# A change to a kernel

A Trainium2 kernel in Tile. Each change is traced through the code before it is run; then its result is given, and at the end why.

## The inputs

From the reference program:

~~~python
kernel_name = 'mk_seq_postln_d2_jaxref_r4_8a5948'
~~~

The reference program's inputs, by name, type and shape:

~~~text
L0_attn_x: float32 [4, 1024, 256]
L0_attn_Wq: float32 [256, 256]
L0_attn_Wk: float32 [256, 256]
L0_attn_Wv: float32 [256, 512]
L0_attn_Wg: float32 [256, 512]
L0_attn_Wgk1: float32 [256, 16]
L0_attn_Wgk2: float32 [16, 256]
L0_attn_bgk2: float32 [256]
L0_attn_Wo: float32 [512, 256]
L0_attn_rms_w: float32 [128]
L0_ffn_ln_gamma: float32 [256]
L0_ffn_ln_beta: float32 [256]
L0_ffn_router_w: float32 [8, 256]
L0_ffn_gate_up_w: float32 [8, 1536, 256]
L0_ffn_down_w: float32 [8, 256, 768]
L0_ffn_shared_gate_up_w: float32 [512, 256]
L0_ffn_shared_down_w: float32 [256, 256]
L1_attn_Wq: float32 [512, 256]
L1_attn_bq: float32 [512]
L1_attn_Wk: float32 [512, 256]
L1_attn_bk: float32 [512]
L1_attn_Wv: float32 [256, 256]
L1_attn_bv: float32 [256]
L1_attn_Wo: float32 [256, 256]
L1_attn_bo: float32 [256]
L1_attn_head_norm_w: float32 [16, 16]
L1_attn_lq1: float32 [16, 16]
L1_attn_lk1: float32 [16, 16]
L1_attn_lq2: float32 [16, 16]
L1_attn_lk2: float32 [16, 16]
L1_ffn_Wr: float32 [256, 8]
L1_ffn_Wi: float32 [8, 256, 256]
L1_ffn_Wo: float32 [8, 256, 256]
~~~

## The kernel

This version passes the check below. Parts that the changes do not touch are left out, as marked.

~~~python
from contextlib import ExitStack
from itertools import zip_longest
import numpy as np
import concourse.bass as bass
import concourse.tile as tile
from concourse import mybir
from concourse.bass import ts
from concourse.masks import make_causal_mask, make_identity
from concourse._compat import with_exitstack
F32 = mybir.dt.float32
AF = mybir.ActivationFunctionType
ALU = mybir.AluOpType
AX = mybir.AxisListType
PSUM = bass.MemoryType.PSUM
P = 128
D = 256
DC = D // P
S = 1024
NT = S // P
E = 8
GH, GV, CH = 4, 512, 64
# ... lines 22 to 24 left out
AH, HD = 16, 16
LAMBDA_INIT = 0.2
SL = 32
VW = HD + 1
class Ctx:
    def __init__(self, tc, const, xres):
        self.tc, self.nc = tc, tc.nc
        self.const, self.xres = const, xres
# ... lines 33 to 42 left out
def layernorm(c, pool, out, src, eps=1e-5):
    nc = c.nc
    st = pool.tile([P, 6], F32, tag="ln_st", name="ln_st")
# ... lines 46 to 50 left out
def bc(ap, axis, n):
    a = ap.unsqueeze(axis)
    shape = list(a.shape)
    shape[axis] = n
    return a.to_broadcast(shape)
def top2(c, pool, logits, n):
    nc = c.nc
    def new(shape, name):
        return pool.tile(shape, F32, tag=name, name=name)
# ... lines 60 to 70 left out
    def first(src, k):
# ... lines 72 to 75 left out
        rk = new([P, n, E], f"t_rk{k}")
# ... lines 77 to 87 left out
def layer0_attention(c, B, x, xT, wq, wk, wv, wg, wgk1, wgk2a, wo, rms_w, router):
    tc, nc, ident = c.tc, c.nc, c.ident
    NG = 4
    GT = NG * P
    with ExitStack() as es:
        wp = es.enter_context(tc.tile_pool(name="a0_w", bufs=1))
        io = es.enter_context(tc.tile_pool(name="a0_io", bufs=2))
        gp = es.enter_context(tc.tile_pool(name="a0_g", bufs=2))
        sp = es.enter_context(tc.tile_pool(name="a0_s", bufs=2))
        st = es.enter_context(tc.tile_pool(name="a0_st", bufs=4))
        ps = es.enter_context(tc.tile_pool(name="a0_ps", bufs=2, space=PSUM))
        ps1 = es.enter_context(tc.tile_pool(name="a0_ps1", bufs=1, space=PSUM))
# ... lines 100 to 109 left out
        wv_s = weight(wv, GV, "wv_s")
        wo_s = wp.tile([P, GH, D], F32)
# ... lines 112 to 148 left out
        for grp in range(B * S // GT):
# ... lines 150 to 189 left out
            for pr in range(2):
                bp = ps1.tile([P, NG, P], F32, tag="bp", name="bp")
# ... lines 192 to 207 left out
                rp = ps1.tile([P, 2, D], F32, tag="bp", name="rp")
# ... lines 209 to 217 left out
            for tt in range(NG):
                vp = ps.tile([P, GV], F32, tag="proj", name="vp")
                rows(vp, wv_s, 0, GV, tt)
                nc.scalar.copy(v[:, tt, :], vp)
            for tt in range(NG):
# ... lines 223 to 236 left out
                before = []
                for ch in range(2):
# ... lines 239 to 245 left out
                    last = tt * P + ch * CH + CH - 1
# ... lines 247 to 270 left out
                sq = sp.tile([P, GH, P], F32, bufs=1)
                nc.scalar.activation(sq, op.rearrange("p (h f) -> p h f", h=GH), AF.Square)
                ss = st.tile([P, GH], F32)
# ... lines 274 to 281 left out
                tp = ps1.tile([P, GH, P], F32, tag="tp", name="tp")
# ... lines 283 to 286 left out
                yp = ps1.tile([P, D], F32, tag="tp", name="yp")
# ... lines 288 to 293 left out
        for _ in ahead:
            pass
def transposed(c, ps, tag, src):
    tp = ps.tile([P, DC, P], F32, tag=tag, name="tp")
    for d in range(DC):
        c.nc.tensor.transpose(tp[:, d, :], src[:, ts(d, P)], c.ident)
    return tp
class Router:
    def __init__(self, c, es, B, gamma, beta, rwT, sguT, sdT):
        tc, nc = c.tc, c.nc
        T = B * S
        TT = T // P
        U32 = mybir.dt.uint32
        kp = es.enter_context(tc.tile_pool(name="r0_k", bufs=1))
        st = es.enter_context(tc.tile_pool(name="r0_st", bufs=4))
        self.es2 = ExitStack()
        wp = self.es2.enter_context(tc.tile_pool(name="r0_w", bufs=1, side="right"))
        sp = self.es2.enter_context(tc.tile_pool(name="r0_s", bufs=1, side="right"))
# ... lines 312 to 332 left out
        at = wp.tile([P, 2, TT], F32)
# ... lines 334 to 337 left out
        def shared(b, h, pg, pu, py):
# ... lines 339 to 349 left out
            for i in range(HB // P):
                acc = c.xres[b * NT + h * (HB // P) + i]
                yp = py[0].tile([P, D], F32, tag=py[1], name="yp")
# ... lines 353 to 355 left out
        def route(b, py, pg, pu):
            lg = sp.tile([P, NT, E], F32, tag="lgs", name="lgs")
            xns = []
            for i in range(NT):
                h, k = divmod(i, HB // P)
# ... lines 361 to 364 left out
                xns.append(xn)
                layernorm(c, st, xn, c.xres[b * NT + i])
                yield
                tp = transposed(c, py[0], py[1], xn)
                for d in range(DC):
                    nc.vector.tensor_scalar(
                        nT[:, d, ts(k, P)], tp[:, d, :], gb[:, 0, d : d + 1], gb[:, 1, d : d + 1],
                        ALU.mult, ALU.add,
                    )
                yield
                lp = py[0].tile([P, E], F32, tag=py[1], name="lg")
                mm(nc, lp, [(nT[:, d, ts(k, P)], rw[:, d, :]) for d in range(DC)])
                nc.scalar.copy(lg[:, i, :], lp)
                yield
                if k == HB // P - 1 and b < B - 2:
                    yield from shared(b, h, pg, pu, py)
            _, oh1, oh2, v1, v2 = top2(c, sp, lg, NT)
            yield
            bs = ts(b, NT)
            nc.vector.tensor_copy(ohs[:, 0, bs, :], oh1)
            nc.vector.tensor_copy(ohs[:, 1, bs, :], oh2)
            d2 = sp.tile([P, NT], F32)
            nc.vector.tensor_tensor(d2, v2, v1, ALU.subtract)
            nc.scalar.activation(d2, d2, AF.Exp)
            g1 = sp.tile([P, NT], F32)
            nc.vector.tensor_scalar(g1, d2, 1.0, None, ALU.add)
            nc.vector.reciprocal(gates[:, 0, bs], g1)
            nc.vector.tensor_tensor(gates[:, 1, bs], d2, gates[:, 0, bs], ALU.mult)
            oh = sp.tile([P, NT, E], F32)
            nc.vector.tensor_tensor(oh, oh1, oh2, ALU.add)
# ... lines 395 to 397 left out
            for i in range(b * NT, b * NT + NT):
                nc.vector.tensor_tensor(free[:, i + 1, :], nt[:, 1, i - b * NT, :], free[:, i, :], ALU.add)
            row = sp.tile([P, NT, E], F32)
            nc.vector.tensor_tensor(row, nt[:, 0], free[:, bs, :], ALU.add)
            for k, o in enumerate((oh1, oh2)):
                r = sp.tile([P, NT, E], F32, tag=f"r{k}", name=f"r{k}")
                nc.vector.tensor_tensor(r, row, o, ALU.mult)
                nc.vector.tensor_reduce(at[:, k, bs], r, AX.X, ALU.add)
            ri = sp.tile([P, 2, NT], U32)
            nc.vector.tensor_copy(ri, at[:, :, bs])
            for i in range(NT):
                for k in range(2):
                    s = nc.gpsimd.indirect_dma_start(
                        rows, bass.IndirectOffsetOnAxis(ap=ri[:, k, i : i + 1], axis=0), xns[i], None
                    )
                    for o in sent:
                        tc.declare_no_dep(s.ins, o.ins, reason="no two tokens have the same row")
                    sent.append(s)
                yield
        self.kp, self.st, self.gb = kp, st, gb
        self.ohs, self.gates, self.at, self.free, self.iEW = ohs, gates, at, free, iEW
        self.route, self.shared = route, shared
def layer0_ffn(c, es0, B, r, wpk):
    tc, nc = c.tc, c.nc
    T = B * S
    TT = T // P
    RB = 256
    NB = 2 * T // RB + E - 1
    NJ = RB // P
    U32 = mybir.dt.uint32
    W1 = DC * 2 * FF
    st0 = r.st
    yp0 = es0.enter_context(tc.tile_pool(name="f0_yt", bufs=3, reuse_waits="tile"))
    ohs, gates, at, free, iEW, gb, rows = r.ohs, r.gates, r.at, r.free, r.iEW, r.gb, r.rows
    with ExitStack() as es:
        wp = es.enter_context(tc.tile_pool(name="f0_w", bufs=1, reuse_waits="tile"))
        ep = es.enter_context(tc.tile_pool(name="f0_e", bufs=2, reuse_waits="tile"))
        sp = es.enter_context(tc.tile_pool(name="f0_s", bufs=3, reuse_waits="tile"))
        pt = es.enter_context(tc.tile_pool(name="f0_pt", bufs=2, space=PSUM, reuse_waits="tile"))
        pg = es.enter_context(tc.tile_pool(name="f0_pg", bufs=2, space=PSUM, reuse_waits="tile"))
        pu = es.enter_context(tc.tile_pool(name="f0_pu", bufs=2, space=PSUM, reuse_waits="tile"))
        py = es.enter_context(tc.tile_pool(name="f0_py", bufs=2, space=PSUM, reuse_waits="tile"))
        outs = tc.dram_tile([NB * RB, D], F32, name="f0_outs")
        def count(shape, pattern, base, mult):
            k = wp.tile(shape, F32, name=f"n{len(consts)}", tag=f"n{len(consts)}")
            nc.gpsimd.iota(k, pattern=pattern, base=base, channel_multiplier=mult, allow_small_or_imprecise_dtypes=True)
            consts.append(k)
# ... lines 445 to 452 left out
        rest = (
            step for b in range(B - 2, B) for h in range(2) for step in r.shared(b, h, ps[1], ps[2], ps[0])
        )
        for k, _ in enumerate(r.route(B - 1, *ps)):
            if k > 3 * NT and k % 2:
                next(rest, None)
# ... lines 459 to 462 left out
        first = wp.tile([P, E + 1], F32)
        nc.vector.memset(first, 0.0)
        nb = wp.tile([P, E], F32)
        nc.vector.tensor_reduce(nb, more, AX.X, ALU.add)
        for e in range(E):
            nc.vector.tensor_tensor(first[:, e + 1 : e + 2], first[:, e : e + 1], nb[:, e : e + 1], ALU.add)
        of = wp.tile([P, NB, E], F32)
        lt = wp.tile([P, NB, E], F32)
        nc.vector.tensor_tensor(of, bc(iNB, 2, E), bc(first[:, 0:E], 1, NB), ALU.is_ge)
        nc.vector.tensor_tensor(lt, bc(iNB, 2, E), bc(first[:, 1 : E + 1], 1, NB), ALU.is_lt)
        nc.vector.tensor_tensor(of, of, lt, ALU.mult)
        def pick(v, name):
            nc.vector.tensor_tensor(lt, of, bc(v, 1, NB), ALU.mult)
            r = wp.tile([P, NB], F32, tag=name, name=name)
            nc.vector.tensor_reduce(r, lt, AX.X, ALU.add)
# ... lines 478 to 480 left out
        nc.vector.tensor_scalar(ex, ex, float(P), iP, ALU.mult, ALU.add)
        nc.vector.tensor_copy(wi, ex)
        off = wp.tile([P, E], F32)
        nc.vector.scalar_tensor_tensor(off, first[:, 0:E], -float(RB), iEW, ALU.mult, ALU.add)
        end = wp.tile([P, E], F32)
        nc.vector.tensor_scalar(end, free[:, TT, :], -1.0, None, ALU.add)
        start = pick(off, "start")
        nc.vector.scalar_tensor_tensor(start, iNB, float(RB), start, ALU.mult, ALU.add)
        last = pick(end, "last")
        xf = wp.tile([P, NB, NJ], F32)
        nc.vector.tensor_tensor(xf, bc(start, 2, NJ), bc(iJ, 1, NB), ALU.add)
        nc.vector.tensor_tensor(xf, xf, bc(last, 2, NJ), ALU.min)
        xi = wp.tile([P, NB, NJ], U32)
        nc.vector.tensor_copy(xi, xf)
        for _ in rest:
            pass
# ... lines 497 to 500 left out
        nc.vector.tensor_reduce(less, of2, AX.X, ALU.add)
        nc.vector.tensor_tensor(less, at, less, ALU.subtract)
        yi = r.kp.tile([P, 2, TT], U32, name="yi", tag="yi")
        nc.vector.tensor_copy(yi, less)
        def rows_of(i):
            w = ep.tile([P, W1 + NF * D], F32, tag="w", name="w")
            nc.gpsimd.indirect_dma_start(w, None, wpk, bass.IndirectOffsetOnAxis(ap=wi[:, i : i + 1], axis=0))
            tp = pt.tile([P, DC, NJ, P], F32, tag="t", name="tx")
            for j in range(NJ):
                x = sp.tile([P, D], F32, tag="xg", name="xg", bufs=4)
                nc.gpsimd.indirect_dma_start(
                    x, None, rows, bass.IndirectOffsetOnAxis(ap=xi[:, i, j : j + 1], axis=0)
                )
                for d in range(DC):
                    nc.tensor.transpose(tp[:, d, j, :], x[:, ts(d, P)], c.ident)
            nT = sp.tile([P, DC, RB], F32, tag="nTb", name="nTb", bufs=2)
            for d in range(DC):
                nc.vector.tensor_scalar(
                    nT[:, d, :], tp[:, d].rearrange("p j q -> p (j q)"), gb[:, 0, d : d + 1],
                    gb[:, 1, d : d + 1], ALU.mult, ALU.add,
# ... lines 521 to 523 left out
        for i in range(NB):
            w1, w2, nT = ahead
            hT = sp.tile([P, NF, RB], F32, tag="hT", name="hT", bufs=2)
            for f in range(0, NF, 2):
                gps = pg.tile([P, 2, RB], F32, tag="g", name="gpb")
                ups = pu.tile([P, 2, RB], F32, tag="u", name="upb")
                for k in range(2):
                    mm(nc, gps[:, k, :], [(w1[:, d, ts(f + k, P)], nT[:, d, :]) for d in range(DC)])
                for k in range(2):
                    mm(nc, ups[:, k, :], [(w1[:, d, ts(NF + f + k, P)], nT[:, d, :]) for d in range(DC)])
                sg = sp.tile([P, 2, RB], F32, tag="sg", name="sgb")
                nc.scalar.activation(sg, gps, AF.Silu)
                nc.vector.tensor_tensor(hT[:, f : f + 2, :], ups, sg, ALU.mult)
            if i + 1 < NB:
                ahead = rows_of(i + 1)
            yp = py.tile([P, NJ, D], F32, tag="y", name="ypb")
            for j in range(NJ):
                mm(nc, yp[:, j, :], [(hT[:, f, ts(j, P)], w2[:, f, :]) for f in range(NF)])
# ... lines 542 to 571 stand in the diff
        nc.sync.dma_start(wv_s, wvT.rearrange("(c p) f -> p c f", p=P))
        wo_s = wp.tile([P, DC, D], F32)
        nc.sync.dma_start(wo_s, woT.rearrange("(c p) f -> p c f", p=P))
        hw = wp.tile([P, DC], F32)
        nc.sync.dma_start(hw, hnw.rearrange("(c p) -> p c", p=P), allow_slow_non_contiguous=True)
        for d in range(DC):
            nc.vector.tensor_scalar(
                wo_s[:, d, :], wo_s[:, d, :], hw[:, d : d + 1], 1.0 - LAMBDA_INIT, ALU.mult, ALU.mult
            )
        bqk_b = wp.tile([P, 2, 512], F32)
        nc.sync.dma_start(bqk_b, bqk.partition_broadcast(P))
        bv_b = wp.tile([P, D], F32)
        nc.sync.dma_start(bv_b, bv.partition_broadcast(P))
        bo_b = wp.tile([P, D], F32)
        nc.sync.dma_start(bo_b, bo.partition_broadcast(P))
        tr = wp.tile([P, NT, 2, 3, 8], F32)
        nc.sync.dma_start(tr, trig.rearrange("(t p) u k f -> p t u k f", p=P))
        lam = wp.tile([P, AH, 2], F32)
        nc.vector.memset(lam, 1.0)
        ls = wp.tile([P, 2, AH], F32)
        with tc.tile_pool(name="a1_l", bufs=1, reuse_waits="tile") as lpool:
            lq = lpool.tile([P, 4, AH, HD], F32)
            nc.sync.dma_start(lq, lqk.partition_broadcast(P))
            lp = lpool.tile([P, 2, AH, HD], F32)
            nc.vector.tensor_tensor(lp[:, 0], lq[:, 0], lq[:, 1], ALU.mult)
            nc.vector.tensor_tensor(lp[:, 1], lq[:, 2], lq[:, 3], ALU.mult)
            nc.vector.tensor_reduce(ls, lp, AX.X, ALU.add)
        nc.scalar.activation(ls, ls, AF.Exp)
        ld = wp.tile([P, AH], F32)
        nc.vector.tensor_tensor(ld, ls[:, 1, :], ls[:, 0, :], ALU.subtract)
        nc.vector.tensor_scalar(lam[:, :, 1], ld, LAMBDA_INIT, None, ALU.subtract)
        BF = mybir.dt.bfloat16
        maskneg = wp.tile([P, 4, P], BF)
        ident16 = wp.tile([P, P], BF)
        with tc.tile_pool(name="a1_k", bufs=1, reuse_waits="tile") as kp:
            mask32 = kp.tile([P, P], F32)
# ... lines 608 to 617 stand in the diff
            nc.gpsimd.memset(w, 0.0)
            nc.gpsimd.memset(w[:, 1, :, HD : HD + 1], 1.0)
            qks.append(w)
        for i in range(2):
            va = wp.tile([P, NT, UH * VW + SL - VW], F32, tag=f"va{i}", name=f"va{i}")
            nc.gpsimd.memset(va, 1.0)
            vas.append(va)
# ... lines 625 to 666 stand in the diff
                for h in range(2):
                    turner.tensor_tensor(
                        r2[:, :, :, h, :], qk[:, :, :, 1 - h, :], bc(tr[:, i, :, 1 + h, :], 2, NS), ALU.mult
# ... lines 670 to 759 stand in the diff
                for j, q0 in parts:
                    if j >= qc * NQ:
                        nc.gpsimd.affine_select(
                            out=e[:, :, at : at + P], in_=e[:, :, at : at + P],
                            pattern=[[0, 2], [1, P]], compare_op=ALU.is_ge, fill=0.0,
# ... lines 765 to 785 stand in the diff
                rl = st.tile([P, NQ, 4], F32, tag="rl", name="rl")
                nc.vector.reciprocal(rl, tp[:, :, :, HD])
                h0 = hh * UH + 2 * g
                nc.vector.tensor_tensor(
                    rl, rl, bc(lam[:, h0 : h0 + 2, :].rearrange("p h k -> p (h k)"), 1, NQ), ALU.mult
                )
                on = sp.tile([P, NQ, 4, HD], F32, tag="on", name="on")
# ... lines 793 to 878 stand in the diff
    with ExitStack() as es:
        wp = es.enter_context(tc.tile_pool(name="f1_w", bufs=1, reuse_waits="tile"))
        lp = es.enter_context(tc.tile_pool(name="f1_l", bufs=2, reuse_waits="tile"))
        sp = es.enter_context(tc.tile_pool(name="f1_s", bufs=3, reuse_waits="tile"))
        st = es.enter_context(tc.tile_pool(name="f1_st", bufs=4, reuse_waits="tile"))
        pt = es.enter_context(tc.tile_pool(name="f1_pt", bufs=2, space=PSUM, reuse_waits="tile"))
        pl = es.enter_context(tc.tile_pool(name="f1_pl", bufs=1, space=PSUM, reuse_waits="tile"))
        py = es.enter_context(tc.tile_pool(name="f1_py", bufs=5, space=PSUM, reuse_waits="tile"))
        rw = wp.tile([P, DC, E], F32)
        nc.sync.dma_start(rw, wr.rearrange("(c p) e -> p c e", p=P))
        ws = [wp.tile([P, DC, EC, D], F32, tag=f"w{i}", name=f"w{i}") for i in range(E // EC)]
        for e in range(E):
            a = lp.tile([P, DC, D], F32, tag="wi", name="wi")
            nc.sync.dma_start(a, wiT[e].rearrange("(c p) f -> p c f", p=P))
            b = lp.tile([P, DC, D], F32, tag="wo", name="wo")
            nc.sync.dma_start(b, wo[e].rearrange("(c p) f -> p c f", p=P))
            wps = py.tile([P, DC, D], F32, tag="yp", name="wps")
            for d in range(DC):
                mm(nc, wps[:, d, :], [(a[:, h, ts(d, P)], b[:, h, :]) for h in range(DC)])
            nc.scalar.copy(ws[e // EC][:, :, e % EC, :], wps)
        xTs = [wp.tile([P, DC, P], F32, tag=f"xT{t}", name=f"xT{t}") for t in range(B * NT)]
        combs = []
        def route(b):
            lg = pl.tile([P, NT, E], F32, tag="lg", name="lg")
            for i in range(NT):
                t = b * NT + i
                tp = transposed(c, pt, "tp", c.xres[t])
                nc.scalar.copy(xTs[t], tp)
                mm(nc, lg[:, i, :], [(xTs[t][:, d, :], rw[:, d, :]) for d in range(DC)])
                yield
            pr, oh1, oh2, _, _ = top2(c, sp, lg, NT)
            oh = sp.tile([P, NT, E], F32)
            nc.vector.tensor_tensor(oh, oh1, oh2, ALU.add)
            comb = wp.tile([P, NT, E], F32, tag=f"comb{b}", name=f"comb{b}")
            nc.vector.tensor_tensor(comb, pr, oh, ALU.mult)
            combs.append(comb)
        def mix(t):
            acc, comb = c.xres[t], combs[t // NT]
            for j in range(E // EC):
                yp = py.tile([P, EC, D], F32, tag="yp", name="yp")
                mm(nc, yp, [(xTs[t][:, d, :], ws[j][:, d]) for d in range(DC)])
                for k in range(EC):
                    e = j * EC + k
                    nc.vector.scalar_tensor_tensor(
                        acc, yp[:, k, :], comb[:, t % NT, e : e + 1], acc, ALU.mult, ALU.add
                    )
            y = sp.tile([P, D], F32)
            layernorm(c, st, y, acc)
            nc.sync.dma_start(out[ts(t, P), :], y)
        for _ in route(0):
            pass
        for b in range(B):
            ahead = route(b + 1) if b + 1 < B else iter(())
            for i in range(NT):
                mix(b * NT + i)
                next(ahead, None)
            for _ in ahead:
                pass
@with_exitstack
def kernel_body(ctx, tc, a, out, phases=(0, 1, 2, 3)):
    nc = tc.nc
    T = a["x"].shape[0]
    B = T // S
    const = ctx.enter_context(tc.tile_pool(name="const", bufs=1))
    xpool = ctx.enter_context(tc.tile_pool(name="xres", bufs=1))
    xres = [xpool.tile([P, D], F32, tag=f"x{t}", name=f"x{t}") for t in range(T // P)]
    c = Ctx(tc, const, xres)
    c.ident = const.tile([P, P], F32, name="ident", tag="ident")
    make_identity(nc, c.ident)
    c.neghalf = const.tile([P, 1], F32, name="neghalf", tag="neghalf")
    nc.vector.memset(c.neghalf, -0.5)
    c.rev = const.tile([P, E], F32, name="rev", tag="rev")
    for e in range(E):
        nc.vector.memset(c.rev[:, e : e + 1], float(E - e))
    router = Router(c, ctx, B, a["m_gamma"], a["m_beta"], a["m_rwT"], a["m_sguT"], a["m_sdT"])
    if 0 in phases:
        layer0_attention(
            c, B, a["x"], a["xT"], a["g_wq"], a["g_wk"], a["g_wv"], a["g_wg"], a["g_wgk1"], a["g_wgk2"],
            a["g_wo"], a["g_rms"], router,
        )
# ... lines 959 to 972 stand in the diff
        for t in range(T // P):
            nc.sync.dma_start(out[ts(t, P), :], xres[t])
def rope_table():
    half = HD // 2
    inv = (np.float32(1.0) / np.float32(10000.0) ** (np.arange(half, dtype=np.float32) / np.float32(half)))
    ang = np.arange(S, dtype=np.float32)[:, None] * inv.astype(np.float32)[None, :]
    cos, sin = np.cos(ang), np.sin(ang)
    k = np.stack([cos, -sin, sin], axis=1)
    return np.ascontiguousarray(np.stack([k * np.float32(HD**-0.5), k], axis=1).astype(np.float32))
def experts(gu, dn):
    gu = gu.reshape(E, DC, P, 2 * FF).transpose(0, 2, 1, 3).reshape(E * P, -1)
    dn = dn.reshape(E, NF, P, D).transpose(0, 2, 1, 3).reshape(E * P, -1)
    return np.concatenate([gu, dn], axis=1)
def layouts(i):
    def t(w):
        return np.swapaxes(np.asarray(w), -1, -2)
    x = np.asarray(i["L0_attn_x"]).reshape(-1, D)
    wq, wk = np.asarray(i["L1_attn_Wq"]), np.asarray(i["L1_attn_Wk"])
    bq, bk = np.asarray(i["L1_attn_bq"]), np.asarray(i["L1_attn_bk"])
    wqk = np.concatenate([wq.reshape(2, 256, D), wk.reshape(2, 256, D)], axis=1)
    bqk = np.concatenate([bq.reshape(2, 256), bk.reshape(2, 256)], axis=1)
    got = {
        "x": x,
        "xT": t(x),
# ... lines 997 to 1010 left out
        "d_wqkT": wqk.transpose(2, 0, 1),
        "d_bqk": bqk,
        "d_wvT": t(i["L1_attn_Wv"]),
        "d_bv": i["L1_attn_bv"],
        "d_woT": t(i["L1_attn_Wo"]),
        "d_bo": i["L1_attn_bo"],
        "d_hnw": np.asarray(i["L1_attn_head_norm_w"]).reshape(-1),
        "d_lqk": np.stack([np.asarray(i[f"L1_attn_{n}"]) for n in ("lq1", "lk1", "lq2", "lk2")]),
        "d_trig": rope_table(),
# ... lines 1020 to 1023 left out
    return {n: np.ascontiguousarray(np.asarray(v)) for n, v in got.items()}
def build(arrays, phases=(0, 1, 2, 3)):
    import concourse.bacc as bacc
    nc = bacc.Bacc("TRN2", target_bir_lowering=False, num_devices=1)
    aps = {
        n: nc.dram_tensor(f"in_{n}", v.shape, mybir.dt.from_np(v.dtype), kind="ExternalInput").ap()
        for n, v in arrays.items()
    }
    out = nc.dram_tensor("out_x", arrays["x"].shape, F32, kind="ExternalOutput").ap()
# ... lines 1033 to 1035 left out
def kernel(**inputs):
    from concourse.bass_utils import run_bass_kernel_spmd
    arrays = layouts(inputs)
    nc = build(arrays)
    r = run_bass_kernel_spmd(nc, [{f"in_{n}": v for n, v in arrays.items()}], core_ids=[0])
    return r.results[0]["out_x"].reshape(np.asarray(inputs["L0_attn_x"]).shape)
~~~

## The check

Each version is built for the chip and then run in the instruction-level simulator with its race detector on. The run must end, and the outputs must be finite and agree with the reference within bounds. A version can fail by a data race, a semaphore race, a deadlock, NaN or inf, wrong values, a read of memory that it has not written, or a refusal by the build. The simulator fills memory that was never written with NaN and refuses most reads of bytes that still belong to an earlier tile. Tile gives a tile its slot at its first write; tiles of one tag take their slots in the order in which the code first writes them, while other ready work may be reordered; a deadlock over slots is found when the kernel is built.

## Change 1, to the kernel above

~~~diff
--- before.py
+++ after.py
@@ -542,30 +542,34 @@
             y = sp.tile([P, NJ, D], F32, tag="yb", name="yb")
             nc.scalar.copy(y, yp)
             nc.sync.dma_start(outs[ts(i, RB), :].rearrange("(j p) d -> p j d", p=P), y)
-    def combine(t):
+    def combine(t, after=None):
         acc = c.xres[t]
         for k in range(2):
             y = yp0.tile([P, D], F32, tag="yt", name="yt")
-            nc.gpsimd.indirect_dma_start(
+            f = nc.gpsimd.indirect_dma_start(
                 y, None, outs, bass.IndirectOffsetOnAxis(ap=yi[:, k, t : t + 1], axis=0)
             )
+            if after is not None:
+                tc.add_manual_dep(
+                    f.ins, after.ins.name, mybir.DependencyInfo(mybir.DependencyClass.NoSync, mybir.DependencyReason.DATA),
+                    reason="not before it is wanted",
+                )
             nc.vector.scalar_tensor_tensor(acc, y, gates[:, k, t : t + 1], acc, ALU.mult, ALU.add)
         layernorm(c, st0, acc, acc)
     return combine
-def layer1_attention(c, B, wqkT, bqk, wvT, bv, woT, bo, hnw, lqk, trig, combine):
-    tc, nc, ident = c.tc, c.nc, c.ident
+class Layer1Attention:
     UH = AH // 2
     NG = UH // 2
     NS = 2 * UH
     QC = 512
     NQ = QC // P
-    LAG = 1
-    BIG = 3.0e38
-    with ExitStack() as es:
+    STEPS = 20
+    LAG = STEPS + 2
+    def __init__(self, c, es, wqkT, bqk, wvT, bv, woT, bo, hnw, lqk, trig):
+        tc, nc, ident = c.tc, c.nc, c.ident
+        UH, NS = self.UH, self.NS
+        BIG = 3.0e38
         wp = es.enter_context(tc.tile_pool(name="a1_w", bufs=1, reuse_waits="tile"))
-        pp = es.enter_context(tc.tile_pool(name="a1_p", bufs=3, space=PSUM, reuse_waits="tile"))
-        po = es.enter_context(tc.tile_pool(name="a1_o", bufs=1, space=PSUM, reuse_waits="tile"))
-        pm = es.enter_context(tc.tile_pool(name="a1_m", bufs=1, space=PSUM, reuse_waits="tile"))
         wqk_s = wp.tile([P, DC, 2, 512], F32)
         nc.sync.dma_start(wqk_s, wqkT.rearrange("(c p) u f -> p c u f", p=P))
         wv_s = wp.tile([P, DC, D], F32)
@@ -608,10 +612,6 @@
             make_causal_mask(nc, mask32, mask_val=-1e30)
             nc.vector.tensor_copy(maskneg, bc(mask32, 1, 4))
             nc.vector.tensor_copy(ident16, ident)
-        bp = es.enter_context(tc.tile_pool(name="a1_b", bufs=2, reuse_waits="tile"))
-        sp = es.enter_context(tc.tile_pool(name="a1_s", bufs=2, reuse_waits="tile"))
-        ee = es.enter_context(tc.tile_pool(name="a1_e", bufs=4, reuse_waits="tile"))
-        st = es.enter_context(tc.tile_pool(name="a1_st", bufs=4, reuse_waits="tile"))
         qks, vas, tops = [], [], []
         for i in range(2):
             w = wp.tile([P, 2, NS, SL], F32, tag=f"qks{i}", name=f"qks{i}")
@@ -625,42 +625,57 @@
             top = wp.tile([P, 4, NT, 8], F32, tag=f"top{i}", name=f"top{i}")
             nc.gpsimd.memset(top, BIG)
             tops.append(top)
-        turn = 0
+        self.wqk_s, self.wv_s, self.wo_s, self.bqk_b, self.bv_b, self.bo_b = wqk_s, wv_s, wo_s, bqk_b, bv_b, bo_b
+        self.tr, self.lam, self.maskneg, self.ident16 = tr, lam, maskneg, ident16
+        self.qks, self.vas, self.tops = qks, vas, tops
+    def run(self, c, B, combine):
+        tc = c.tc
+        with ExitStack() as es:
+            self.pp = es.enter_context(tc.tile_pool(name="a1_p", bufs=3, space=PSUM, reuse_waits="tile"))
+            self.po = es.enter_context(tc.tile_pool(name="a1_o", bufs=1, space=PSUM, reuse_waits="tile"))
+            self.pm = es.enter_context(tc.tile_pool(name="a1_m", bufs=1, space=PSUM, reuse_waits="tile"))
+            self.bp = es.enter_context(tc.tile_pool(name="a1_b", bufs=2, reuse_waits="tile"))
+            self.sp = es.enter_context(tc.tile_pool(name="a1_s", bufs=2, reuse_waits="tile"))
+            self.ee = es.enter_context(tc.tile_pool(name="a1_e", bufs=4, reuse_waits="tile"))
+            self.st = es.enter_context(tc.tile_pool(name="a1_st", bufs=4, reuse_waits="tile"))
+            for i in range(NT):
+                combine(i)
+            with tc.manual_schedule(engines={mybir.EngineType.PE}):
+                self.steps(c, B, combine)
+    def steps(self, c, B, combine):
+        tc, nc, ident = c.tc, c.nc, c.ident
+        UH, NG, NS, QC, NQ = self.UH, self.NG, self.NS, self.QC, self.NQ
+        pp, po, pm, bp, sp, ee, st = self.pp, self.po, self.pm, self.bp, self.sp, self.ee, self.st
+        wqk_s, wv_s, wo_s, bqk_b, bv_b, bo_b = self.wqk_s, self.wv_s, self.wo_s, self.bqk_b, self.bv_b, self.bo_b
+        tr, lam, maskneg, ident16 = self.tr, self.lam, self.maskneg, self.ident16
         xTs, o, kTs, qTs = {}, {}, {}, {}
         def work(u, name):
             if u == 0:
                 return pp.tile([P, 2, QC], F32, tag="sc", name=name)[:, 0, :]
             return pm.tile([P, QC], F32, tag="m", name=name)
-        def load_x(b, i):
-            if i == 0:
-                xTs[b] = bp.tile([P, DC, S], F32, tag="xT", name="xT", bufs=1)
-            tp = work(2 * b, "tp")[:, 0:D].rearrange("p (d q) -> p d q", d=DC)
-            for d in range(DC):
-                nc.tensor.transpose(tp[:, d, :], c.xres[b * NT + i][:, ts(d, P)], ident)
-            nc.scalar.copy(xTs[b][:, :, ts(i, P)], tp)
-        def to_slots(u, out, src):
-            tp = work(u, "tps").rearrange("p (g q) -> p g q", g=NG)
-            for g in range(NG):
-                nc.tensor.transpose(tp[:, g, :], src[:, 4 * g : 4 * g + 4, :], ident)
-            nc.scalar.copy(out, tp)
         def prepare(u):
-            nonlocal turn
             b, hh = divmod(u, 2)
             kT = kTs[u] = bp.tile([P, NG, S], F32, tag="kT", name="kT")
             qT = qTs[u] = bp.tile([P, NG, S], F32, tag="qT", name="qT")
-            va = vas[u % 2]
-            for i in range(NT):
-                if hh == 0:
-                    load_x(b, i)
-                    yield
-                elif b + 1 < B:
-                    combine(b * NT + NT + i)
-                xT = xTs[b]
-                w = qks[turn]
-                turn = (turn + 1) % 2
+            va = self.vas[u % 2]
+            if hh == 0:
+                xTs[b] = bp.tile([P, DC, S], F32, tag="xT", name="xT", bufs=1)
+            xT = xTs[b]
+            def inputs(tp, i):
+                v = tp.rearrange("p (d q) -> p d q", d=DC)
+                for d in range(DC):
+                    nc.tensor.transpose(v[:, d, :], c.xres[b * NT + i][:, ts(d, P)], ident)
+                nc.scalar.copy(xT[:, :, ts(i, P)], v)
+            def to_slots(out, src):
+                tp = work(u, "tps").rearrange("p (g q) -> p g q", g=NG)
+                for g in range(NG):
+                    nc.tensor.transpose(tp[:, g, :], src[:, 4 * g : 4 * g + 4, :], ident)
+                nc.scalar.copy(out, tp)
+            def turn(i):
+                w = self.qks[i % 2]
                 qkp = work(u, "qkp")
                 mm(nc, qkp, [(xT[:, d, ts(i, P)], wqk_s[:, d, hh, :]) for d in range(DC)])
-                qk = sp.tile([P, 2, NS, 2, 8], F32)
+                qk = sp.tile([P, 2, NS, 2, 8], F32, tag="qk", name="qk")
                 nc.vector.tensor_tensor(qk.rearrange("p u s h f -> p (u s h f)"), qkp, bqk_b[:, hh, :], ALU.add)
                 turner = nc.vector if u == 0 else nc.gpsimd
                 r2 = sp.tile([P, 2, NS, 2, 8], F32, tag="rot2", name="rot2")
@@ -670,90 +685,118 @@
                     )
                 v = qk.rearrange("p u s h f -> p u (s h) f")
                 turner.tensor_tensor(v, v, bc(tr[:, i, :, 0, :], 2, 2 * NS), ALU.mult)
-                turner.tensor_tensor(
+                last = turner.tensor_tensor(
                     w.rearrange("p u s w -> p (u s) w")[:, :, 0:HD],
                     qk.rearrange("p u s h f -> p (u s) (h f)"),
                     r2.rearrange("p u s h f -> p (u s) (h f)"), ALU.add,
                 )
-                yield
-                vp = work(u, "vp")[:, 0 : UH * HD].rearrange("p (h f) -> p h f", f=HD)
+                if hh == 1 and b + 1 < B:
+                    combine(b * NT + NT + i, last)
+            def values(i):
+                m = work(u, "vp")
+                vp = m[:, 0 : UH * HD].rearrange("p (h f) -> p h f", f=HD)
                 mm(nc, vp, [(xT[:, d, ts(i, P)], wv_s[:, d, ts(hh, P)]) for d in range(DC)])
                 nc.vector.tensor_tensor(
                     va[:, i, 0 : UH * VW].rearrange("p (h w) -> p h w", w=VW)[:, :, 0:HD], vp,
                     bv_b[:, ts(hh, P)].rearrange("p (h w) -> p h w", w=HD), ALU.add,
                 )
+                if hh == 0 and i + 1 < NT:
+                    inputs(m[:, UH * HD : UH * HD + D], i + 1)
+            if hh == 0:
+                inputs(work(u, "tp")[:, 0:D], 0)
                 yield
-                to_slots(u, kT[:, :, ts(i, P)], w[:, 1])
-                yield
-                to_slots(u, qT[:, :, ts(i, P)], w[:, 0])
-                yield
+            for i in range(NT + 1):
+                if i < NT:
+                    turn(i)
+                    yield
+                if i:
+                    to_slots(kT[:, :, ts(i - 1, P)], self.qks[(i - 1) % 2][:, 1])
+                    yield
+                if i < NT:
+                    values(i)
+                    yield
+                if i:
+                    to_slots(qT[:, :, ts(i - 1, P)], self.qks[(i - 1) % 2][:, 0])
+                    yield
         banks = [([(i, i, i + 1) for i in range(4)], (slice(0, 4), slice(7, 8)), True)]
         banks += [([(i, i, i + 1) for i in range(4, 8)], (slice(4, 8), slice(7, 8)), True)]
         banks += [([(i, 0, 4)], (slice(i, i + 1), slice(0, 4)), False) for i in range(4, 8)]
         banks += [([(2, 0, 2), (6, 4, 6)], (slice(2, 7, 4), slice(4, 6)), False)]
         banks += [([(3, 0, 2), (7, 4, 6)], (slice(3, 8, 4), slice(4, 6)), False)]
         banks += [([(i, i - 1, i) for i in (1, 3, 5, 7)], (slice(1, 8, 2), slice(6, 7)), False)]
-        def maxima(n):
+        def maxima(n, t):
             u, g = divmod(n, NG)
-            kT, qT, top = kTs[u], qTs[u], tops[n % 2]
-            for parts, (ri, rk), diag in banks:
-                for pair in range(2):
-                    sc = pp.tile([P, 2, QC], F32, tag="sc", name="sc")
-                    if diag:
-                        for half in range(2):
-                            nc.tensor.matmul(
-                                sc[:, half, :], lhsT=ident16, rhs=maskneg.rearrange("p b k -> p (b k)"),
-                                start=True, stop=False,
-                            )
-                    at = 0
-                    for n, (i, k0, k1) in enumerate(parts):
-                        w = (k1 - k0) * P
-                        for half in range(2):
-                            s = 2 * pair + half
-                            sl = slice(SL * s, SL * s + SL)
-                            nc.tensor.matmul(
-                                sc[:, half, at : at + w], lhsT=qT[sl, g, ts(i, P)],
-                                rhs=kT[sl, g, k0 * P : k1 * P], start=not diag,
-                                stop=not diag or n == len(parts) - 1,
-                            )
-                        at += w
-                    out = top[:, 2 * pair : 2 * pair + 2, ri, rk]
-                    nc.vector.tensor_reduce(
-                        out, sc.rearrange("p h (a b k) -> p h a b k", a=out.shape[2], k=P), AX.X, ALU.max,
-                        negate=True,
+            kT, qT, top = kTs[u], qTs[u], self.tops[n % 2]
+            k, pair = divmod(t, 2)
+            parts, (ri, rk), diag = banks[k]
+            sc = pp.tile([P, 2, QC], F32, tag="sc", name="sc")
+            todo = []
+            if diag:
+                for half in range(2):
+                    nc.tensor.matmul(
+                        sc[:, half, :], lhsT=ident16, rhs=maskneg.rearrange("p b k -> p (b k)"),
+                        start=True, stop=False,
                     )
-                    yield
+            at = 0
+            for k, (i, k0, k1) in enumerate(parts):
+                w = (k1 - k0) * P
+                for half in range(2):
+                    s = 2 * pair + half
+                    sl = slice(SL * s, SL * s + SL)
+                    todo.append(
+                        (sc[:, half, at : at + w], qT[sl, g, ts(i, P)], kT[sl, g, k0 * P : k1 * P],
+                         not diag, not diag or k == len(parts) - 1)
+                    )
+                at += w
+            def after():
+                out = top[:, 2 * pair : 2 * pair + 2, ri, rk]
+                nc.vector.tensor_reduce(
+                    out, sc.rearrange("p h (a b k) -> p h a b k", a=out.shape[2], k=P), AX.X, ALU.max,
+                    negate=True,
+                )
+            return todo, after
+        def least(n):
+            u, g = divmod(n, NG)
             nm = st.tile([P, 4, NT], F32, tag="nm", name="nm")
-            nc.vector.tensor_reduce(nm, top, AX.X, ALU.min)
-            tp = pm.tile([4 * NT, P], F32, tag="m", name="tpm")
-            nc.tensor.transpose(tp, nm.rearrange("p s i -> p (s i)"), ident)
-            nmT = st.tile([4 * NT, P], F32, tag="nmT", name="nmT")
-            nc.vector.tensor_copy(nmT, tp)
-            for s in range(4):
-                r = SL * s + HD
-                nc.sync.dma_start(
-                    qT[r : r + 1, g, :].rearrange("o (i q) -> o i q", q=P), nmT[NT * s : NT * s + NT, :]
-                )
-            yield
-        def attend(n):
+            nc.vector.tensor_reduce(nm, self.tops[n % 2], AX.X, ALU.min)
+            def job():
+                tp = pm.tile([4 * NT, P], F32, tag="m", name="tpm")
+                nc.tensor.transpose(tp, nm.rearrange("p s i -> p (s i)"), ident)
+                nmT = st.tile([4 * NT, P], F32, tag="nmT", name="nmT")
+                nc.vector.tensor_copy(nmT, tp)
+                for s in range(4):
+                    r = SL * s + HD
+                    nc.sync.dma_start(
+                        qTs[u][r : r + 1, g, :].rearrange("o (i q) -> o i q", q=P), nmT[NT * s : NT * s + NT, :]
+                    )
+            return job
+        items = []
+        for qc in range(S // QC):
+            d0 = qc * NQ
+            of = [[(j, 0)] for j in range(d0 + 1)] + [[(d0 + 1, P), (d0 + 3, 3 * P)], [(d0 + 2, 2 * P)]]
+            items += [(qc, parts, k == 0, k == len(of) - 1) for k, parts in enumerate(of)]
+        assert 2 * len(items) == self.STEPS and 2 * len(banks) == self.STEPS - 2
+        es_, oas = {}, {}
+        def numerators(n, t):
             u, g = divmod(n, NG)
-            b, hh = divmod(u, 2)
-            kT, qT, va = kTs[u], qTs[u], vas[u % 2]
-            if hh == 0 and g == 0:
-                o[b] = bp.tile([P, NT, AH, HD], F32, tag="o", name="o", bufs=2)
-            def numerators(qc, parts, pair):
-                w = sum(QC - q0 for _, q0 in parts)
-                sc = pp.tile([P, 2, QC], F32, tag="sc", name="sa")
-                at = 0
-                for j, q0 in parts:
-                    for half in range(2):
-                        s = 2 * pair + half
-                        sl = slice(SL * s, SL * s + SL)
-                        nc.tensor.matmul(
-                            sc[:, half, at : at + QC - q0], lhsT=kT[sl, g, ts(j, P)],
-                            rhs=qT[sl, g, qc * QC + q0 : (qc + 1) * QC], start=True, stop=True,
-                        )
-                    at += QC - q0
+            kT, qT = kTs[u], qTs[u]
+            k, other = divmod(t, 2)
+            pair = 1 - other
+            qc, parts, _, _ = items[k]
+            w = sum(QC - q0 for _, q0 in parts)
+            sc = pp.tile([P, 2, QC], F32, tag="sc", name="sa")
+            todo = []
+            at = 0
+            for j, q0 in parts:
+                for half in range(2):
+                    s = 2 * pair + half
+                    sl = slice(SL * s, SL * s + SL)
+                    todo.append(
+                        (sc[:, half, at : at + QC - q0], kT[sl, g, ts(j, P)],
+                         qT[sl, g, qc * QC + q0 : (qc + 1) * QC], True, True)
+                    )
+                at += QC - q0
+            def after():
                 e = ee.tile([P, 2, QC], F32, tag="e", name="e")
                 nc.scalar.activation(e[:, :, 0:w], sc[:, :, 0:w], AF.Exp)
                 at = 0
@@ -765,21 +808,33 @@
                             base=0, channel_multiplier=-1,
                         )
                     at += QC - q0
-                return e
-            def values(oa, es_, qc, parts):
-                at = 0
-                for j, q0 in parts:
-                    for s in range(4):
-                        h = 2 * g + s // 2
-                        nc.tensor.matmul(
-                            oa[SL * s : SL * s + SL, q0:QC],
-                            lhsT=va[:, j, h * VW : h * VW + SL], rhs=es_[s // 2][:, s % 2, at : at + QC - q0],
-                            start=j == 0, stop=j == qc * NQ + 2,
-                        )
-                    at += QC - q0
-            def combine(oa, qc):
-                ot = sp.tile([P, QC], F32, tag="ot", name="ot")
-                nc.scalar.copy(ot, oa)
+                es_[n, k, pair] = e
+            return todo, after
+        def values_of(n, k):
+            u, g = divmod(n, NG)
+            b, hh = divmod(u, 2)
+            va = self.vas[u % 2]
+            qc, parts, first, last = items[k]
+            if first:
+                oas[0] = po.tile([P, QC], F32, tag="oa", name="oa")
+            if hh == 0 and g == 0 and k == 0:
+                o[b] = bp.tile([P, NT, AH, HD], F32, tag="o", name="o", bufs=2)
+            oa, ob = oas[0], o[b]
+            at = 0
+            for p, (j, q0) in enumerate(parts):
+                for s in range(4):
+                    h = 2 * g + s // 2
+                    nc.tensor.matmul(
+                        oa[SL * s : SL * s + SL, q0:QC],
+                        lhsT=va[:, j, h * VW : h * VW + SL], rhs=es_[n, k, s // 2][:, s % 2, at : at + QC - q0],
+                        start=first and p == 0, stop=last and p == len(parts) - 1,
+                    )
+                at += QC - q0
+            if not last:
+                return None
+            ot = sp.tile([P, QC], F32, tag="ot", name="ot")
+            nc.scalar.copy(ot, oa)
+            def job():
                 tp = pm.tile([P, NQ, 4, SL], F32, tag="m", name="tpo")
                 for i in range(NQ):
                     nc.tensor.transpose(tp[:, i, :, :], ot[:, ts(i, P)], ident)
@@ -793,86 +848,87 @@
                 nc.vector.tensor_tensor(on, tp[:, :, :, 0:HD], bc(rl, 3, HD), ALU.mult)
                 ov = on.rearrange("p q (h k) f -> p q h k f", k=2)
                 nc.gpsimd.tensor_tensor(
-                    o[b][:, qc * NQ : (qc + 1) * NQ, h0 : h0 + 2, :], ov[:, :, :, 0, :], ov[:, :, :, 1, :], ALU.add
+                    ob[:, qc * NQ : (qc + 1) * NQ, h0 : h0 + 2, :], ov[:, :, :, 0, :], ov[:, :, :, 1, :], ALU.add
                 )
-            late = []
-            def finish():
-                oa, done, qc, parts, last = late.pop(0)
-                values(oa, done, qc, parts)
-                if last:
-                    combine(oa, qc)
-            for qc in range(S // QC):
-                d0 = qc * NQ
-                items = [[(j, 0)] for j in range(d0 + 1)]
-                items += [[(d0 + 1, P), (d0 + 3, 3 * P)], [(d0 + 2, 2 * P)]]
-                oa = po.tile([P, QC], F32, tag="oa", name="oa")
-                for k, parts in enumerate(items):
-                    e1 = numerators(qc, parts, 1)
-                    yield
-                    e0 = numerators(qc, parts, 0)
-                    late.append((oa, (e0, e1), qc, parts, k == len(items) - 1))
-                    if len(late) > 1:
-                        finish()
-                    yield
-            finish()
-            yield
-        def project(b, i):
+            return job
+        def project(b, i, banks, tag):
             t = b * NT + i
             ob = o[b]
-            sq = sp.tile([P, AH, HD], F32)
+            sq = sp.tile([P, AH, HD], F32, tag="sq", name="sq")
             nc.gpsimd.tensor_tensor(sq, ob[:, i], ob[:, i], ALU.mult)
-            ss = st.tile([P, AH], F32)
+            ss = st.tile([P, AH], F32, tag="ss", name="ss")
             nc.vector.tensor_reduce(ss, sq, AX.X, ALU.add)
             rs = rsqrt(c, st, ss, 1.0 / HD, 1e-6, AH, "hn")
             on = sp.tile([P, AH, HD], F32, tag="onn", name="onn")
             nc.gpsimd.tensor_tensor(on, ob[:, i], bc(rs, 2, HD), ALU.mult)
-            tp = transposed(c, pm, "m", on.rearrange("p h f -> p (h f)"))
-            oT = sp.tile([P, DC, P], F32)
-            nc.scalar.copy(oT, tp)
-            xb = sp.tile([P, D], F32)
+            xb = sp.tile([P, D], F32, tag="xb", name="xb")
             nc.gpsimd.tensor_tensor(xb, c.xres[t], bo_b, ALU.add)
             yield
-            yp = pm.tile([P, D], F32, tag="m", name="yp")
+            tp = transposed(c, banks, tag, on.rearrange("p h f -> p (h f)"))
+            oT = sp.tile([P, DC, P], F32, tag="oT", name="oT")
+            nc.scalar.copy(oT, tp)
+            yield
+            yp = banks.tile([P, D], F32, tag=tag, name="yp")
             mm(nc, yp, [(oT[:, d, :], wo_s[:, d, :]) for d in range(DC)])
             nc.vector.tensor_tensor(xb, yp, xb, ALU.add)
             layernorm(c, st, c.xres[t], xb)
-            yield
-        def taken(gen, n):
-            for _ in range(n):
-                next(gen, None)
-                yield
-        def beside(streams):
-            most = max(n for n, _ in streams)
-            for t in range(most):
-                for n, gen in streams:
-                    if (t + 1) * n // most > t * n // most:
-                        next(gen, None)
-            for _, gen in streams:
-                for _ in gen:
+        U, N, STEPS, LAG = 2 * B, 2 * B * NG, self.STEPS, self.LAG
+        US = STEPS * NG
+        for _ in prepare(0):
+            pass
+        due, soon = [], []
+        prep, left, outs = iter(()), 0, []
+        for s in range(N * STEPS + LAG):
+            n1, t1 = divmod(s, STEPS)
+            n2, t2 = divmod(s - LAG, STEPS)
+            first = maxima(n1, t1) if n1 < N and t1 < STEPS - 2 else ([], lambda: None)
+            second = numerators(n2, t2) if n2 >= 0 else ([], lambda: None)
+            for pieces in zip_longest(first[0], second[0]):
+                for piece in pieces:
+                    if piece is not None:
+                        out, l, r, start, stop = piece
+                        nc.tensor.matmul(out, lhsT=l, rhs=r, start=start, stop=stop)
+            first[1]()
+            second[1]()
+            if soon:
+                job = values_of(*soon.pop())
+                if job:
+                    due.append((s + 1, job))
+            if n2 >= 0 and t2 % 2:
+                soon.append((n2, t2 // 2))
+            if n1 < N and t1 == STEPS - 2:
+                due.insert(0, (s + 1, least(n1)))
+            u, k = divmod(s, US)
+            if u + 1 < U and k == LAG + 2:
+                prep, left = prepare(u + 1), US - k
+            if s % (2 * US) == LAG + 4 and s > 2 * US:
+                b = s // (2 * US) - 1
+                outs = [project(b, i, pm, "m") for i in range(NT)]
+            if outs and (s - LAG) % STEPS == 6:
+                p = outs.pop(0)
+                next(p)
+                for d in (6, 12):
+                    due.append((s + d, lambda p=p: next(p, None)))
+            at = next((i for i, (d, _) in enumerate(due) if d <= s), None)
+            if at is not None:
+                due.pop(at)[1]()
+            elif left:
+                next(prep, None)
+            left -= left > 0
+            if u + 1 < U and k == US - 1:
+                for _ in prep:
                     pass
-        for i in range(NT):
-            combine(i)
-        U, N = 2 * B, 2 * B * NG
-        steps = [NT * (5 if u % 2 == 0 else 4) for u in range(U)]
-        prep = (step for u in range(U) for step in prepare(u))
-        for _ in taken(prep, steps[0]):
-            pass
-        for n in range(N + LAG):
-            streams = []
-            if n < N:
-                streams.append((21, maxima(n)))
-            if n >= LAG:
-                streams.append((21, attend(n - LAG)))
-            u, k = divmod(n, NG)
-            if u + 1 < U and k >= LAG:
-                at = [steps[u + 1] * (k + d - LAG) // (NG - LAG) for d in (0, 1)]
-                streams.append((at[1] - at[0], taken(prep, at[1] - at[0])))
-            if n - LAG >= 2 * NG:
-                streams.append((2, project(*divmod(n - LAG - 2 * NG, 2 * NG))))
-            beside(streams)
-        for m in range(N - 2 * NG, N):
-            for _ in project(*divmod(m, 2 * NG)):
-                pass
+        if soon:
+            due.append((0, values_of(*soon.pop())))
+        for _, job in due:
+            job()
+        outs = [project(B - 1, i, pp, "sc") for i in range(NT)]
+        for i in range(NT + 1):
+            if i < NT:
+                next(outs[i])
+                next(outs[i])
+            if i:
+                next(outs[i - 1], None)
 def layer1_ffn(c, B, wr, wiT, wo, out):
     tc, nc = c.tc, c.nc
     EC = 2
@@ -959,14 +1015,15 @@
     else:
         for t in range(T // P):
             nc.sync.dma_start(xres[t], a["x"][ts(t, P), :])
+    second = Layer1Attention(
+        c, ctx, a["d_wqkT"], a["d_bqk"], a["d_wvT"], a["d_bv"], a["d_woT"], a["d_bo"], a["d_hnw"], a["d_lqk"],
+        a["d_trig"],
+    )
     if 1 in phases:
         combine = layer0_ffn(c, ctx, B, router, a["m_w"])
         router.es2.close()
     if 2 in phases:
-        layer1_attention(
-            c, B, a["d_wqkT"], a["d_bqk"], a["d_wvT"], a["d_bv"], a["d_woT"], a["d_bo"], a["d_hnw"], a["d_lqk"],
-            a["d_trig"], combine,
-        )
+        second.run(c, B, combine)
     if 3 in phases:
         layer1_ffn(c, B, a["e_wr"], a["e_wiT"], a["e_wo"], out)
     else:
~~~

### Trace

1. The hunks, in order.
- `combine(t, after=None)`: keeps the handle `f` of the gather and may add a NoSync edge to `after`. Touches tag `yt`.
- `layer1_attention` becomes `Layer1Attention`. `__init__` opens only `a1_w` on the outer stack and fills weights, `qks`, `vas`, `tops`.
- `run` opens the PSUM pools (`a1_p` 3, `a1_o` 1, `a1_m` 1) and SBUF pools, then traces `steps` with PE order manual.
- `prepare`: `inputs`, `turn`, `values` and `to_slots` are rearranged. Tags `sc`, `m`, `xT`, `kT`, `qT`.
- `maxima`, `least`, `numerators`, `values_of` become per-step pieces. Tags `sc`, `nm`, `e`, `oa`, `ot`.
- `project` has three parts. A single loop over `s` replaces `beside`.
- `kernel_body` builds `second` before `layer0_ffn`.

2. PSUM. `sc` is `[P, 2, 512]` F32, two banks, times 3 = 6; `oa` 1; `m` 1. That is exactly 8 banks. The final `project(B - 1, i, pp, "sc")` asks for 1 KiB tiles in two-bank slots, which fit.

3. SBUF. `a1_w` per partition: `wqk_s` 8192, `wv_s` and `wo_s` 2048 each, `hw` 8, `bqk_b` 4096, `bv_b` and `bo_b` 1024 each, `tr` 1536, `lam` 128, `ls` 128, `ld` 64, masks 1280, `qks` 8192, `vas` 2·4832, `tops` 2048: about 41 KB. It now also lives through both FFN phases. In `layer0_ffn` it meets `f0_e`, `f0_s` and the router's right-side pools. The router's right-side tiles are partly in left-out lines, so that total cannot be formed. This remains a residual risk of refusal. The attention phase itself holds what it held before.

4. Names. `zip_longest` is already imported. Class constants are defined before use, and `steps` rebinds every pool and weight it uses. `turn` is now a function and the old `nonlocal turn` is gone. In `maxima` the loop reuses `k`, but `parts` was taken before and `after` uses only `pair`, `ri`, `rk`. In `numerators` nothing reassigns `k` before `es_[n, k, pair] = e`. The lambda binds `p=p`.

5. Does `prepare` read anything before its write? With `hh == 0`, `inputs(...,0)` fills block 0. `turn(0)` reads it, and `values(0)` ends with `inputs(m[:, 128:384], 1)` ahead of `turn(1)`. At i=7 the guard `i + 1 < NT` stops it. At i=8 only the two `to_slots` for block 7 run. `qks[i % 2]` is written by `turn(i)`; block i−1 is read from the other buffer, by the q transpose at the latest, before `turn(i+1)` writes that one. Every block gets its k and q written.

6. `values` puts `vp` (columns 0–127) and the next x transposes (128–383) in one bank. Could PE write while VectorE reads? They share one tile; Tile serialises same-bank accesses of two engines within a tensor, so the transposes wait for the `tensor_tensor`, and the ScalarE copy follows them. The `vp` accumulation is complete by then, so transposes clearing `has_written` (the Trainium skill's PSUM page: bits over bank and quadrant, not data) spoil nothing.

7. Matmuls interleaved by `zip_longest`. LAG=22 is even, so `t1` and `t2` have equal parity; maxima uses `pair`, numerators `1 - pair`. The four 32-row tiles go to four banks: `sc` halves 0 and 1, `sa` halves 0 and 1. The TensorE page warns that different row tiles must not write one bank together, and here each has its own. In a diagonal group, `start=True` on the mask covers the bank and later parts accumulate with `start=False`; the interleaved writes hit other banks.

8. Counts. Items: qc=0 gives 1+2=3, qc=1 gives 5+2=7; 2·10=20=`STEPS`. Banks: 1+1+4+1+1+1=9; 18=`STEPS - 2`. Both asserts hold.

9. Is `least` before the numerators? For n, maxima runs s=20n..20n+17. At 20n+18 the reduce is traced and the job is inserted first with d=20n+19, so it runs at 20n+19. `numerators(n, 0)` comes at 20n+22 and reads the row the DMA wrote; Tile sees that as read after write. `maxima(n+2)` rewrites the same `top` only at 20n+40.

10. Slot cycles. PE is in code order; it is enough that each tile is traced to its last use before the tile that takes its slot is first written.
- `kT`/`qT`, 2 slots: `prepare(u+1)` begins at s=80u+24. The last numerators of u−1 are at 80u+21, which is earlier.
- `vas`: the last `values_of` of u−1 is at 80u+22, also before 80u+24.
- `e`, 4 slots: items k pair 1, k pair 0 and k+1 pair 1 are live when `values_of(n,k)` runs, three in all.
- `oa`, 1 slot: `ot` is copied in the closing call, before the next `first`.
- `xT`, 1 slot: its reads end with `prepare(2b+1)`.
- `o`, 2 slots: `o[2]` is asked for at s=344. Projections of batch 0 take their first part at 188, 208, … 328, and only that part reads `ob`.
- `m`: every tile is consumed before its yield or return.

With that, the earliest unscheduled instruction can always proceed.

11. Does preparation finish in time? 33 yields at most; 56 steps from k=24, about 14 taken by due jobs, leaves about 42. `if u + 1 < U and k == US - 1` drains the rest anyway before `maxima` needs the new kT.

12. Is `o[b]` complete when projected? For b=0, the last values are traced at s=182, their job is due at 183, and `outs` starts at 186 with its first pop at 188. The least jobs fall at 179 and 199, so nothing holds it back. At the end, `soon` holds the final item; its `values_of` has `last` true, so it returns a job, and all of `due` runs before the last projections. Batch B−2's last pop is at 160B+8, inside the loop's end of 160B+21. Its later parts, due at +6 and +12, run in the loop or in the flush.

13. Final loop: part 1 and 2 of i, then part 3 of i−1. `xb` and `oT` have two live at most against 2 slots.

14. `combine` with `after`: used only for `hh == 1`, hence u odd, where `turner` is `nc.gpsimd`. The gather is on the same engine, so a NoSync edge is enough. `after` was traced earlier, so the dependency makes no cycle. Reads of that batch's `xres` come only in `prepare(2b+2)`, traced later. `yi` is in `r.kp` and `yt` in `ctx`, both still open.

15. Stack order: `a1_w` opens after the router's pools and before `f0_yt`, all on `ctx`; `es2` is on the right side and closes separately. No crossing of lifetimes shows.

16. Weighing. The riskiest new access is the write into the `kT`/`qT` and `vas` buffers of unit u−1; `k == LAG + 2` closes it, two steps after the last reader. What remains unsettled is the SBUF total in `layer0_ffn` and the manual order on PE, for which the traced order gives no cycle. The forecast is that the version passes.

Verdict before the run: it passes the check (chance of passing: 79 in 100).

### Result

The version passed the check. It also gave the right result on a Trainium2 chip.

## Why change 1 passed

A near version deadlocked:

~~~text
DeadlockException: Deadlock detected!
Tile xb_21751 (needed by I-21752, InstTensorTensor from kernel.py::865) is waiting for a slot of tag 'xb' (without tag= or offset=, a tile's tag is its name) of pool 'a1_s' (bufs=2); all of that tag's slots are held by xb_21727, xb_21739.
Tile tp_22117 (needed by I-22118, InstMatmult from kernel.py::299) is waiting for a slot of tag 'tp' (without tag= or offset=, a tile's tag is its name) of pool 'f1_pt' (bufs=2); all of that tag's slots are held by tp_22105, tp_22111.
Tile tp_21828 (needed by I-21829, InstMatmult from kernel.py::299) is waiting for a slot of tag 'm' of pool 'a1_m' (bufs=1); all of that tag's slots are held by tp_21823.
[cut]
~~~

From that version to this one (the hunks that bear on the fault; 2 others are left out):

~~~diff
--- before.py
+++ after.py
@@ -809,5 +809,5 @@
                         )
                     at += QC - q0
-                es_[pair] = e
+                es_[n, k, pair] = e
             return todo, after
         def values_of(n, k):
@@ -827,5 +827,5 @@
                     nc.tensor.matmul(
                         oa[SL * s : SL * s + SL, q0:QC],
-                        lhsT=va[:, j, h * VW : h * VW + SL], rhs=es_[s // 2][:, s % 2, at : at + QC - q0],
+                        lhsT=va[:, j, h * VW : h * VW + SL], rhs=es_[n, k, s // 2][:, s % 2, at : at + QC - q0],
                         start=first and p == 0, stop=last and p == len(parts) - 1,
                     )
@@ -865,9 +865,9 @@
             nc.gpsimd.tensor_tensor(xb, c.xres[t], bo_b, ALU.add)
             yield
-            tp = transposed(c, pm, "m", on.rearrange("p h f -> p (h f)"))
+            tp = transposed(c, banks, tag, on.rearrange("p h f -> p (h f)"))
             oT = sp.tile([P, DC, P], F32, tag="oT", name="oT")
             nc.scalar.copy(oT, tp)
             yield
-            yp = pm.tile([P, D], F32, tag="m", name="yp")
+            yp = banks.tile([P, D], F32, tag=tag, name="yp")
             mm(nc, yp, [(oT[:, d, :], wo_s[:, d, :]) for d in range(DC)])
             nc.vector.tensor_tensor(xb, yp, xb, ALU.add)
@@ -923,8 +923,11 @@
         for _, job in due:
             job()
-        outs = [project(B - 1, i) for i in range(NT)]
-        for _ in range(3):
-            for p in outs:
-                next(p, None)
+        outs = [project(B - 1, i, pp, "sc") for i in range(NT)]
+        for i in range(NT + 1):
+            if i < NT:
+                next(outs[i])
+                next(outs[i])
+            if i:
+                next(outs[i - 1], None)
 def layer1_ffn(c, B, wr, wiT, wo, out):
     tc, nc = c.tc, c.nc
~~~

The easiest place to break is the final drain of `project`. `xb` and `oT` have two slots each in `a1_s`, and PE runs in code order. The passing loop `for i in range(NT + 1):` runs parts one and two of tile i, then part three of i−1. So at most two of each are live, and tile i+2 finds a slot.

The near version ran `for _ in range(3):` over all eight generators. All eight transpose pairs then preceded the first output projection in PE order. The message shows it: a third `xb` (`xb_21751`) waits on `xb_21727` and `xb_21739`, which only part three frees. It also shows `tp_21828` waiting for the single `m` slot held by `tp_21823`. By the spacing of the ids these are the fourth and third transposes. The third cannot be copied out, because `oT` has two slots and the first is freed by a matmul queued behind the fourth transpose. That closes the cycle; the `xb` wait follows from it, since no transpose reads `xb`. The rule is the stated slot order plus the code's manual PE order.

The same fix keyed `es_[n, k, pair]`. With `es_[pair]`, the deferred `values_of` would read item k+1's pair 1, because `second[1]()` runs before `soon.pop()`. That is not run, since the build stopped first.

The trace in hindsight. The forecast was right. Step 13 decided it: "two live at most against 2 slots" is exactly what the near version broke. Step 10 counted the `e` slots and saw that k+1 is live when `values_of(n,k)` runs, but step 4 only noted the key and did not say why n and k are needed.

Step 14 is false at "Reads of that batch's `xres` come only in `prepare(2b+2)`": `project` also reads `c.xres[t]` for `xb`, and `combine` reads `acc`. Both are ordered by dependencies. Step 7 credits the row-tile warning to the TensorE page, but it stands on the PSUM page; the point itself holds.

Step 16 named the `kT`/`qT` and `vas` buffers as riskiest; the near run points at the tail drain. The result settles step 3's space doubt, which rested on left-out lines.

To carry over. Where PE order is manual and generators are drained in rounds, count how many tiles of each tag are traced before the first one's last use and compare that with `bufs`, the drain after the main loop included. Where a consumer is deferred by a step, check that the dictionary key still names the item it was meant for.
